# A change to a kernel

A Trainium2 kernel in Tile for eight cores. Each change is traced through the code before it is run; then its result is given, and at the end why.

## The inputs

From the reference program:

~~~python
kernel_name = 'mk_prb_d1_jaxref_r4_7df91a'
_drawn_inputs = setup_float32
def setup_float32(seed: int=0):
    np.random.seed(seed)
    _w = jnp.asarray
    def _L0_attn_setup():
        import math
        import jax, jax.numpy as jnp
        import numpy as np
        IN_F, OUT_F, HID = (1024, 1024, 1024)
        WINDOW, STRIPES = (6, 3)
        def make_sparse_mask(n_in=IN_F, n_out=OUT_F, window=WINDOW, stripes=STRIPES):
            m = np.zeros((n_in, n_out), dtype=np.float32)
            stride = int(math.sqrt(n_in))
            for k in range(stripes):
                ps = stride * k
                for i in range(0, n_in, window):
                    m[ps + i:ps + i + window, i:i + window] = 1.0
            mb = m.astype(bool)
            return jnp.asarray((mb | mb.T).astype(np.float32))
        key = jax.random.key(0)
        k1, k2, k3, k4 = jax.random.split(key, 4)
        scale = 1.0 / math.sqrt(IN_F)
        x = jax.random.normal(k1, (8, 192, IN_F), dtype=jnp.float32)
        w1 = jax.random.normal(k2, (HID, IN_F), dtype=jnp.float32) * scale
        w2 = jax.random.normal(k3, (OUT_F, HID), dtype=jnp.float32) * scale
        b2 = jax.random.normal(k4, (OUT_F,), dtype=jnp.float32) * scale
        return {'x': x, 'w1': w1, 'w2': w2, 'b2': b2, 'sparse_mask': make_sparse_mask()}
    _L0_attn_in = _L0_attn_setup()
    def _L0_ffn_setup():
        import jax, jax.numpy as jnp
        import numpy as np
        E4M3_MAX = 448.0
        E5M2_MAX = 57344.0
        EPS = 1e-12
        IN_FEATURES = 1024
        OUT_FEATURES = 1024
        BATCH, SEQ = (1, 512)
        def _amax_to_scale(amax, fp8_max):
            return fp8_max / jnp.maximum(amax, EPS)
        def _to_fp8_saturated(t, fp8_max, fp8_dtype):
            return jnp.clip(t, -fp8_max, fp8_max).astype(fp8_dtype)
        key = jax.random.key(0)
        kx, kw, kb = jax.random.split(key, 3)
        x = jax.random.normal(kx, (BATCH, SEQ, IN_FEATURES), dtype=jnp.float32)
        weight = jax.random.normal(kw, (OUT_FEATURES, IN_FEATURES), dtype=jnp.float32) * 0.02
        bias = jax.random.normal(kb, (OUT_FEATURES,), dtype=jnp.float32) * 0.02
        return {'x': x, 'weight': weight, 'bias': bias}
    _L0_ffn_in = _L0_ffn_setup()
    _d = {'L0_attn_x': _L0_attn_in['x'], 'L0_attn_w1': _L0_attn_in['w1'], 'L0_attn_w2': _L0_attn_in['w2'], 'L0_attn_b2': _L0_attn_in['b2'], 'L0_attn_sparse_mask': _L0_attn_in['sparse_mask'], 'L0_ffn_weight': _L0_ffn_in['weight'], 'L0_ffn_bias': _L0_ffn_in['bias']}
    _x0 = _d['L0_attn_x']
    _d['L0_attn_x'] = jax.random.normal(jax.random.fold_in(jax.random.key(0), 1), (8, 512, 1024), dtype=_x0.dtype)
    del _x0
    return _d
def setup_float32(seed=0):
    import zlib
    import numpy as np
    out = dict(_drawn_inputs(seed))
    spreads = {}
    factors = {'L0_attn_b2': 4.58, 'L0_ffn_bias': 3.428}
    for name, (base, spread) in spreads.items():
        noise = np.random.default_rng([zlib.crc32(name.encode()), seed]).standard_normal(out[name].shape)
        drawn = base * np.exp(spread * noise) if base else spread * noise
        out[name] = jnp.asarray(drawn.astype(out[name].dtype))
    for name, factor in factors.items():
        out[name] = (out[name] * factor).astype(out[name].dtype)
    return out
def setup_inputs():
    return {k: jnp.asarray(v).astype(jnp.bfloat16) for k, v in setup_float32(0).items()}
~~~

## The kernel

This version passes the check below.

~~~python
from concourse import mybir
from concourse.libnrt import PhysicalAddress, get_dma_mask_from_physical, logical_to_physical_core_id
from concourse.masks import make_identity
F32 = mybir.dt.float32
BF = mybir.dt.bfloat16
ALU = mybir.AluOpType
ACT = mybir.ActivationFunctionType
AX = mybir.AxisListType
CORES = ("core_a", "core_b", "hbm")
C_X = float(2**21 + 1)
C_W = float(2**20 + 1)
def input_shard_spec():
    return {
        "L0_attn_x": (CORES, None, None),
        "L0_attn_w1": (None, "core_a"),
        "L0_attn_w2": (("core_b", "hbm"), None),
        "L0_attn_sparse_mask": ("core_a", ("core_b", "hbm")),
        "L0_ffn_weight": (CORES, None),
    }
def kernel(tc, ins, outs):
    nc = tc.nc
    x_d, w1_d, w2_d = ins["L0_attn_x"], ins["L0_attn_w1"], ins["L0_attn_w2"]
    b2_d, mask_d = ins["L0_attn_b2"], ins["L0_attn_sparse_mask"]
    fw_d, fb_d = ins["L0_ffn_weight"], ins["L0_ffn_bias"]
    out_d = outs[0]
    pieces = [(i, c * 512, 512) for i in range(4) for c in range(2)][:7] + [(3, 512, 256), (3, 768, 256)]
    with (
        tc.sbuf_pool(name="const", bufs=1) as cp,
        tc.sbuf_pool(name="work", bufs=2) as wp,
        tc.psum_pool(name="ptp", bufs=2) as ptp,
        tc.psum_pool(name="pacc", bufs=5) as pacc,
        tc.psum_pool(name="psm", bufs=1) as psm,
        tc.manual_schedule(),
    ):
        fw = cp.tile([128, 1024], BF, name="fw")
        x = [cp.tile([128, 1024], BF, name=f"x{i}") for i in range(4)]
        w2 = cp.tile([128, 2, 1024], BF, name="w2")
        w1 = [cp.tile([128, 2, 512], BF, name=f"w1_{k}") for k in range(4)]
        mask = cp.tile([128, 4, 256], BF, name="mask")
        b2 = cp.tile([1, 1024], BF, name="b2")
        fb = cp.tile([1, 1024], BF, name="fb")
        attn_mine = [cp.tile([128, 256], BF, name=f"attn_mine{i}") for i in range(4)]
        attn_all = [cp.tile([128, 8, 256], BF, name=f"attn_all{i}") for i in range(4)]
        wqT_mine = [cp.tile([128, 2, 128], BF, name=f"wqT_mine{i}") for i in range(4)]
        wqT_all = [cp.tile([128, 8, 2, 128], BF, name=f"wqT_all{i}") for i in range(4)]
        wm_mine = cp.tile([1, 1], F32, name="wm_mine")
        wm_all = cp.tile([1, 8, 1], F32, name="wm_all")
        xm_mine = cp.tile([1, 1], F32, name="xm_mine")
        xm_all = cp.tile([1, 8, 1], F32, name="xm_all")
        o = [cp.tile([128, n], BF, name=f"o{j}") for j, (_, _, n) in enumerate(pieces)]
        o_all = [cp.tile([128, 8, n], BF, name=f"o_all{j}") for j, (_, _, n) in enumerate(pieces)]
        w1v = w1_d[:, :].rearrange("(k p) s -> p k s", p=128)
        def load_x(i):
            nc.sync.dma_start(out=x[i][:], in_=x_d[0, i * 128 : (i + 1) * 128, :])
        nc.sync.dma_start(out=fw[:], in_=fw_d[:, :])
        nc.sync.dma_start(out=w2[:], in_=w2_d[:, :].rearrange("(a p) d -> p a d", p=128))
        load_x(0)
        load_x(1)
        for k in range(4):
            nc.sync.dma_start(out=w1[k][:], in_=w1v[:, 2 * k : 2 * k + 2, :])
        nc.sync.dma_start(out=mask[:], in_=mask_d[:, :].rearrange("(i p) t -> p i t", p=128))
        nc.sync.dma_start(out=b2[:], in_=b2_d[:].rearrange("(o t) -> o t", o=1))
        nc.sync.dma_start(out=fb[:], in_=fb_d[:].rearrange("(o t) -> o t", o=1))
        load_x(2)
        load_x(3)
        warm = cp.tile([128, 512], BF, name="warm")
        nc.vector.memset(warm[:], 0.0)
        dummy = cp.tile([128, 8], BF, name="dummy")
        nc.scalar.activation(out=dummy[:], in_=warm[:, 0:8], func=ACT.Gelu)
        ident = cp.tile([128, 128], F32, name="ident")
        identb = cp.tile([128, 128], BF, name="identb")
        make_identity(nc, ident[:])
        nc.vector.tensor_copy(out=identb[:], in_=ident[:])
        ones = cp.tile([1, 128], F32, name="ones")
        nc.vector.memset(ones[:], 1.0)
        onesb = cp.tile([1, 128], BF, name="onesb")
        nc.vector.memset(onesb[:], 1.0)
        eps = cp.tile([128, 1], F32, name="eps")
        nc.vector.memset(eps[:], 1e-5)
        mhalf = cp.tile([128, 1], F32, name="mhalf")
        nc.vector.memset(mhalf[:], -0.5)
        for r in range(8):
            p = pacc.tile([128, 512], F32, name="acc")
            nc.tensor.matmul(p[:], warm[:, 0:128], warm[:], start=True, stop=True)
        stats = cp.tile([128, 4, 2, 6], F32, name="stats")
        mv = [cp.tile([128, 2], F32, name=f"mv{i}") for i in range(4)]
        rstd = [cp.tile([128, 1], F32, name=f"rstd{i}") for i in range(4)]
        nmr = [cp.tile([128, 1], F32, name=f"nmr{i}") for i in range(4)]
        nm = [cp.tile([128, 1], F32, name=f"nm{i}") for i in range(4)]
        ss = [cp.tile([128, 1], F32, name=f"ss{i}") for i in range(4)]
        fbB = cp.tile([128, 1024], BF, name="fbB")
        xmx = cp.tile([128, 4, 2], F32, name="xmx")
        xmn = cp.tile([128, 4, 2], F32, name="xmn")
        xnT = [cp.tile([128, 8, 128], BF, name=f"xnT{i}") for i in range(4)]
        xqT = [cp.tile([128, 8, 128], BF, name=f"xqT{i}") for i in range(4)]
        def partition_max(col, dst):
            p = psm.tile([128, 128], F32, name="sm")
            nc.tensor.transpose(p[0:1, :], col, ident[:])
            nc.vector.tensor_reduce(out=dst, in_=p[0:1, :], axis=AX.X, op=ALU.max)
        def global_scale(all_, limit, name):
            m = cp.tile([1, 1], F32, name=name + "_m")
            nc.vector.tensor_reduce(out=m[:], in_=all_[:, :, 0], axis=AX.X, op=ALU.max)
            p = psm.tile([128, 128], F32, name="sm")
            nc.tensor.matmul(p[:, 0:1], ones[:], m[:], start=True, stop=True)
            sc = cp.tile([128, 2], F32, name=name + "_s")
            nc.vector.tensor_scalar(out=sc[:, 1:2], in0=p[:, 0:1], scalar1=1e-12, scalar2=1.0 / limit,
                                    op0=ALU.max, op1=ALU.mult)
            nc.vector.reciprocal(out=sc[:, 0:1], in_=sc[:, 1:2])
            return sc
        def rstd_ops(i):
            nc.gpsimd.tensor_tensor(out=rstd[i][:], in0=rstd[i][:], in1=mhalf[:], op=ALU.pow)
            nc.gpsimd.tensor_tensor(out=nmr[i][:], in0=nm[i][:], in1=rstd[i][:], op=ALU.mult)
        def bn(i):
            for h in range(2):
                nc.vector.bn_stats(out=stats[:, i, h, :], in_=x[i][:, h * 512 : (h + 1) * 512])
            nc.vector.bn_aggr(out=mv[i][:], in_=stats[:, i, :, :])
        def bn_end(i):
            nc.vector.tensor_scalar(out=rstd[i][:], in0=mv[i][:, 1:2], scalar1=eps[:], scalar2=None, op0=ALU.add)
            nc.vector.tensor_scalar(out=nm[i][:], in0=mv[i][:, 0:1], scalar1=-1.0, scalar2=None, op0=ALU.mult)
            rstd_ops(i)
        def act_mean(i):
            nc.scalar.activation(out=fbB[:], in_=x[i][:], func=ACT.Identity, scale=-1.0 / 1024.0, accum_out=nm[i][:])
        def act_var(i):
            nc.scalar.activation(out=fbB[:], in_=x[i][:], func=ACT.Square, bias=nm[i][:], accum_out=ss[i][:])
            nc.vector.tensor_scalar(out=rstd[i][:], in0=ss[i][:], scalar1=1.0 / 1024.0, scalar2=eps[:],
                                    op0=ALU.mult, op1=ALU.add)
            rstd_ops(i)
        def fold(i):
            f = {0: x[i], 1: x[i]}
            ops = (ALU.max, ALU.min)
            for n in (512, 256, 128):
                for j in range(2):
                    t = wp.tile([128, n], BF, name=f"f{n}", bufs=2)
                    nc.vector.tensor_tensor(out=t[:], in0=f[j][:, 0:n], in1=f[j][:, n : 2 * n], op=ops[j])
                    f[j] = t
            for j in range(2):
                nc.vector.tensor_reduce(out=xmx[:, i, j : j + 1], in_=f[j][:], axis=AX.X, op=ops[j])
        def fold_norm(i):
            nc.vector.tensor_scalar(out=xmn[:, i, :], in0=xmx[:, i, :], scalar1=nm[i][:],
                                    scalar2=rstd[i][:], op0=ALU.add, op1=ALU.mult)
        xn = {}
        def normalize(i):
            xn[i] = wp.tile([128, 1024], BF, name="q")
            nc.vector.tensor_scalar(out=xn[i][:], in0=x[i][:], scalar1=rstd[i][:], scalar2=nmr[i][:],
                                    op0=ALU.mult, op1=ALU.add)
        def transposes(src):
            p = ptp.tile([128, 8, 128], BF, name="tp")
            for k in range(8):
                nc.tensor.transpose(p[:, k, :], src[:, k * 128 : (k + 1) * 128], identb[:])
            return p
        def transpose8(src, dst):
            p = transposes(src)
            nc.scalar.copy(out=dst, in_=p[:])
        with tc.collective(
            replica_groups=[list(range(8))],
            shared_outs=[t[:] for t in attn_all + wqT_all + [wm_all, xm_all] + o_all],
            sems=10 + len(pieces),
        ) as cc:
            s_wm, s_xm = cc.sems[:2]
            s_attn, s_wq, s_o = cc.sems[2:6], cc.sems[6:10], cc.sems[10:]
            def bcast(dst, src, sem):
                inc = cc.remote_dma_broadcast_einops(dst, src, remote_sem=sem, repeat="R p f -> S p R f")
                cc.wait_inc(sem, inc, acquire=[dst])
            wcol = cp.tile([128, 1], F32, name="wcol")
            nc.vector.tensor_reduce(out=wcol[:], in_=fw[:], axis=AX.X, op=ALU.max, apply_absolute_value=True)
            partition_max(wcol[:], wm_mine[:])
            bcast(wm_all[:], wm_mine[:], s_wm)
            w2T = cp.tile([128, 8, 256], BF, name="w2T")
            for h in range(2):
                transpose8(w2[:, h, :], w2T[:, :, h * 128 : (h + 1) * 128])
            bn(0)
            bn_end(0)
            bn(1)
            bn_end(1)
            normalize(0)
            fold(0)
            normalize(1)
            fold(1)
            pa = [pacc.tile([128, 512], F32, name="acc") for i in range(4)]
            def attn_mm(i, k):
                nc.tensor.matmul(pa[i][:, 0:256], w1[k // 2][:, k % 2, i * 128 : (i + 1) * 128], w2T[:, k, :],
                                 start=(k == 0), stop=(k == 7))
            for k in range(6):
                for i in range(4):
                    attn_mm(i, k)
            for i in range(4):
                for k in range(6, 8):
                    attn_mm(i, k)
            act_mean(2)
            for i in range(4):
                nc.vector.tensor_tensor(out=attn_mine[i][:], in0=pa[i][:, 0:256], in1=mask[:, i, :], op=ALU.mult)
                bcast(attn_all[i][:], attn_mine[i][:], s_attn[i])
            transpose8(xn[0], xnT[0][:])
            ws = global_scale(wm_all, 448.0, "ws")
            wsc = cp.tile([128, 1], F32, name="wsc")
            nc.vector.tensor_scalar(out=wsc[:], in0=ws[:, 0:1], scalar1=C_W, scalar2=None, op0=ALU.mult)
            wt = wp.tile([128, 1024], F32, name="v")
            nc.scalar.activation(out=wt[:], in_=fw[:], func=ACT.Abs, scale=wsc[:])
            act_var(2)
            transpose8(xn[1], xnT[1][:])
            wv = wp.tile([128, 1024], F32, name="v")
            nc.vector.tensor_scalar(out=wv[:], in0=fw[:], scalar1=ws[:, 0:1], scalar2=None, op0=ALU.mult)
            wd = wp.tile([128, 1024], F32, name="d", bufs=1)
            nc.vector.scalar_tensor_tensor(out=wd[:], in0=wt[:], scalar=C_W * 2.0**-6, in1=wv[:], op0=ALU.max, op1=ALU.subtract)
            wq = cp.tile([128, 1024], BF, name="wq")
            nc.vector.scalar_tensor_tensor(out=wq[:], in0=wt[:], scalar=C_W * 2.0**-6, in1=wd[:], op0=ALU.max, op1=ALU.subtract)
            bn(3)
            bn_end(3)
            fold(2)
            fold(3)
            for i in range(4):
                fold_norm(i)
            xcol = cp.tile([128, 1], F32, name="xcol")
            nc.vector.tensor_reduce(out=xcol[:], in_=xmn[:], axis=AX.XY, op=ALU.max, apply_absolute_value=True)
            normalize(2)
            normalize(3)
            g = [cp.tile([128, 2, 512], BF, name=f"g{i}") for i in range(4)]
            xb = [cp.tile([128, 2, 512], F32, name=f"xb{i}") for i in range(4)]
            def y_start(i, c):
                p = pacc.tile([128, 512], F32, name="acc")
                nc.tensor.matmul(p[:], onesb[:], b2[:, c * 512 : (c + 1) * 512], start=True, stop=False)
                return p
            def y_piece(p, i, c, j):
                for a in range(2):
                    nc.tensor.matmul(p[:], xnT[i][:, 4 * a + j, :], attn_all[j][:, a * 4 + 2 * c : a * 4 + 2 * c + 2, :],
                                     start=False, stop=(j == 3 and a == 1))
            def y_end(p, i, c):
                nc.scalar.activation(out=g[i][:, c, :], in_=p[:], func=ACT.Gelu)
            def y(i):
                for c in range(2):
                    p = y_start(i, c)
                    for j in range(4):
                        y_piece(p, i, c, j)
                    y_end(p, i, c)
            py = {(i, c): y_start(i, c) for i in range(2) for c in range(2)}
            def y01(j):
                for i in range(2):
                    for c in range(2):
                        y_piece(py[i, c], i, c, j)
            y01(0)
            y01(1)
            ptw = transposes(wq)
            for m in range(4):
                nc.scalar.copy(out=wqT_mine[m][:], in_=ptw[:, 2 * m : 2 * m + 2, :])
                bcast(wqT_all[m][:].rearrange("p r k n -> p r (k n)"), wqT_mine[m][:].rearrange("p k n -> p (k n)"), s_wq[m])
            y01(2)
            partition_max(xcol[:], xm_mine[:])
            bcast(xm_all[:], xm_mine[:], s_xm)
            transpose8(xn[2], xnT[2][:])
            y01(3)
            for i in range(2):
                for c in range(2):
                    y_end(py[i, c], i, c)
            transpose8(xn[3], xnT[3][:])
            for c in range(2):
                p = pacc.tile([128, 512], F32, name="acc")
                nc.tensor.matmul(p[:], onesb[:], fb[:, c * 512 : (c + 1) * 512], start=True, stop=True)
                nc.scalar.copy(out=fbB[:, c * 512 : (c + 1) * 512], in_=p[:])
            for i in range(4):
                nc.gpsimd.tensor_tensor(out=xb[i][:].rearrange("p c n -> p (c n)"), in0=x[i][:], in1=fbB[:], op=ALU.add)
            y(2)
            xs = global_scale(xm_all, 57344.0, "xs")
            inv = cp.tile([128, 1], F32, name="inv")
            nc.vector.tensor_tensor(out=inv[:], in0=xs[:, 1:2], in1=ws[:, 1:2], op=ALU.mult)
            qa = cp.tile([128, 4], F32, name="qa")
            qb = cp.tile([128, 4], F32, name="qb")
            for i in range(4):
                nc.vector.tensor_scalar(out=qa[:, i : i + 1], in0=rstd[i][:], scalar1=xs[:, 0:1], scalar2=None, op0=ALU.mult)
                nc.vector.tensor_scalar(out=qb[:, i : i + 1], in0=nmr[i][:], scalar1=xs[:, 0:1], scalar2=None, op0=ALU.mult)
            v_, q_ = {}, {}
            def quant_v(i):
                v_[i] = wp.tile([128, 1024], F32, name="v")
                nc.scalar.activation(out=v_[i][:], in_=x[i][:], func=ACT.Identity,
                                     scale=qa[:, i : i + 1], bias=qb[:, i : i + 1])
            def quant(i):
                v = v_[i]
                d = wp.tile([128, 1024], F32, name="d", bufs=1)
                nc.vector.scalar_tensor_tensor(out=d[:], in0=v[:], scalar=C_X, in1=v[:], op0=ALU.mult, op1=ALU.subtract)
                q_[i] = wp.tile([128, 1024], BF, name="q")
                nc.vector.scalar_tensor_tensor(out=q_[i][:], in0=v[:], scalar=C_X, in1=d[:], op0=ALU.mult, op1=ALU.subtract)
            def residual(i):
                for c in range(2):
                    nc.vector.tensor_tensor(out=xb[i][:, c, :], in0=g[i][:, c, :], in1=xb[i][:, c, :], op=ALU.add)
            def ffn(j):
                i, n0, n = pieces[j]
                p = pacc.tile([128, 512], F32, name="acc")
                r0, rn = n0 // 128, n // 128
                for k in range(8):
                    nc.tensor.matmul(p[:, 0:n], xqT[i][:, k, :], wqT_all[k // 2][:, r0 : r0 + rn, k % 2, :],
                                     start=(k == 0), stop=(k == 7))
                nc.vector.scalar_tensor_tensor(out=o[j][:], in0=p[:, 0:n], scalar=inv[:],
                                               in1=xb[i][:].rearrange("p c n -> p (c n)")[:, n0 : n0 + n],
                                               op0=ALU.mult, op1=ALU.add)
            quant_v(0)
            quant_v(1)
            quant(0)
            transpose8(q_[0], xqT[0][:])
            quant(1)
            residual(0)
            quant_v(2)
            ffn(0)
            transpose8(q_[1], xqT[1][:])
            ffn(1)
            quant(2)
            quant_v(3)
            residual(1)
            ffn(2)
            transpose8(q_[2], xqT[2][:])
            ffn(3)
            quant(3)
            y(3)
            residual(2)
            ffn(4)
            transpose8(q_[3], xqT[3][:])
            ffn(5)
            residual(3)
            for j in range(6, len(pieces)):
                ffn(j)
            def store(j, lo, hi, src):
                i, n0, n = pieces[j]
                nc.sync.dma_start(
                    out=out_d[lo:hi, i * 128 : (i + 1) * 128, n0 : n0 + n].rearrange("r p n -> p r n"), in_=src)
            for arm in tc.SwitchCoreId([mybir.EngineType.Pool, mybir.EngineType.SP], n=512):
                rank = arm.logical % 8
                node = arm.node_id_4
                phys = [logical_to_physical_core_id(arm.logical - rank + d, node, trn_type="TRN2") for d in range(8)]
                masks = [get_dma_mask_from_physical(phys[d], phys[0]) for d in range(8)]
                root = PhysicalAddress.from_phys(phys[0])
                for j in range(len(pieces)):
                    if rank:
                        cc.remote_dma(o_all[j][:, rank, :], o[j][:], remote_sem=s_o[j], pid=root.pnc,
                                      routing_id=root.rid, dma_engine_mask=masks[rank])
                    else:
                        store(j, 0, 1, o[j][:].rearrange("p (r n) -> p r n", r=1))
                        cc.wait_inc(s_o[j], sum(m.bit_count() for m in masks[1:]), acquire=[o_all[j][:]])
                        store(j, 1, 8, o_all[j][:, 1:8, :])
~~~

## The check

Each version is built for the chip and then run in the instruction-level simulator with its race detector on. The run must end, and the outputs must be finite and agree with the reference within bounds. A version can fail by a data race, a semaphore race, a deadlock, NaN or inf, wrong values, a read of memory that it has not written, or a refusal by the build. The simulator fills memory that was never written with NaN and refuses most reads of bytes that still belong to an earlier tile. Tile gives a tile its slot at its first write; tiles of one tag take their slots in the order in which the code first writes them, while other ready work may be reordered; a deadlock over slots is found when the kernel is built.

## Change 1, to the kernel above

~~~diff
--- before.py
+++ after.py
@@ -1,4 +1,4 @@
-from concourse import mybir
+from concourse import bass, mybir
 from concourse.libnrt import PhysicalAddress, get_dma_mask_from_physical, logical_to_physical_core_id
 from concourse.masks import make_identity
 F32 = mybir.dt.float32
@@ -13,9 +13,7 @@
     return {
         "L0_attn_x": (CORES, None, None),
         "L0_attn_w1": (None, "core_a"),
-        "L0_attn_w2": (("core_b", "hbm"), None),
-        "L0_attn_sparse_mask": ("core_a", ("core_b", "hbm")),
-        "L0_ffn_weight": (CORES, None),
+        "L0_attn_sparse_mask": ("core_a", None),
     }
 def kernel(tc, ins, outs):
     nc = tc.nc
@@ -23,7 +21,8 @@
     b2_d, mask_d = ins["L0_attn_b2"], ins["L0_attn_sparse_mask"]
     fw_d, fb_d = ins["L0_ffn_weight"], ins["L0_ffn_bias"]
     out_d = outs[0]
-    pieces = [(i, c * 512, 512) for i in range(4) for c in range(2)][:7] + [(3, 512, 256), (3, 768, 256)]
+    pieces = [(0, 0, 512), (1, 0, 512), (0, 512, 512), (2, 0, 512), (1, 512, 512), (3, 0, 512), (2, 512, 512),
+              (3, 512, 256), (3, 768, 256)]
     with (
         tc.sbuf_pool(name="const", bufs=1) as cp,
         tc.sbuf_pool(name="work", bufs=2) as wp,
@@ -36,33 +35,35 @@
         x = [cp.tile([128, 1024], BF, name=f"x{i}") for i in range(4)]
         w2 = cp.tile([128, 2, 1024], BF, name="w2")
         w1 = [cp.tile([128, 2, 512], BF, name=f"w1_{k}") for k in range(4)]
-        mask = cp.tile([128, 4, 256], BF, name="mask")
+        mask = cp.tile([128, 4, 2, 128], BF, name="mask")
         b2 = cp.tile([1, 1024], BF, name="b2")
         fb = cp.tile([1, 1024], BF, name="fb")
-        attn_mine = [cp.tile([128, 256], BF, name=f"attn_mine{i}") for i in range(4)]
-        attn_all = [cp.tile([128, 8, 256], BF, name=f"attn_all{i}") for i in range(4)]
-        wqT_mine = [cp.tile([128, 2, 128], BF, name=f"wqT_mine{i}") for i in range(4)]
-        wqT_all = [cp.tile([128, 8, 2, 128], BF, name=f"wqT_all{i}") for i in range(4)]
+        CI = [(c, m) for c in range(2) for m in range(2)]
+        attn_mine = {cm: cp.tile([128, 2, 128], BF, name=f"attn_mine{cm[0]}{cm[1]}") for cm in CI}
+        attn_all = {cm: cp.tile([128, 8, 2, 128], BF, name=f"attn_all{cm[0]}{cm[1]}") for cm in CI}
+        wqT_mine = {cm: cp.tile([128, 4, 64], BF, name=f"wqT_mine{cm[0]}{cm[1]}") for cm in CI}
+        wqT_all = {cm: cp.tile([128, 8, 4, 64], BF, name=f"wqT_all{cm[0]}{cm[1]}") for cm in CI}
         wm_mine = cp.tile([1, 1], F32, name="wm_mine")
+        wm_copy = cp.tile([1, 1], F32, name="wm_copy")
         wm_all = cp.tile([1, 8, 1], F32, name="wm_all")
         xm_mine = cp.tile([1, 1], F32, name="xm_mine")
         xm_all = cp.tile([1, 8, 1], F32, name="xm_all")
         o = [cp.tile([128, n], BF, name=f"o{j}") for j, (_, _, n) in enumerate(pieces)]
-        o_all = [cp.tile([128, 8, n], BF, name=f"o_all{j}") for j, (_, _, n) in enumerate(pieces)]
+        o_all = [cp.tile([128, 7, n], BF, name=f"o_all{j}") for j, (_, _, n) in enumerate(pieces)]
+        pid = nc.sync.partition_id()
+        quarter = pid % 4
         w1v = w1_d[:, :].rearrange("(k p) s -> p k s", p=128)
-        def load_x(i):
+        maskv = mask_d[:, :].rearrange("(i p) t -> p i t", p=128)
+        for i in range(2):
             nc.sync.dma_start(out=x[i][:], in_=x_d[0, i * 128 : (i + 1) * 128, :])
-        nc.sync.dma_start(out=fw[:], in_=fw_d[:, :])
-        nc.sync.dma_start(out=w2[:], in_=w2_d[:, :].rearrange("(a p) d -> p a d", p=128))
-        load_x(0)
-        load_x(1)
-        for k in range(4):
-            nc.sync.dma_start(out=w1[k][:], in_=w1v[:, 2 * k : 2 * k + 2, :])
-        nc.sync.dma_start(out=mask[:], in_=mask_d[:, :].rearrange("(i p) t -> p i t", p=128))
+        for c in range(2):
+            nc.sync.dma_start(out=fw[c * 64 : (c + 1) * 64, :], in_=fw_d[bass.ds(pid * 64 + c * 512, 64), :])
+        nc.sync.dma_start(out=fb[:], in_=fb_d[:].rearrange("(o t) -> o t", o=1))
         nc.sync.dma_start(out=b2[:], in_=b2_d[:].rearrange("(o t) -> o t", o=1))
-        nc.sync.dma_start(out=fb[:], in_=fb_d[:].rearrange("(o t) -> o t", o=1))
-        load_x(2)
-        load_x(3)
+        for i in range(2, 4):
+            nc.sync.dma_start(out=x[i][:], in_=x_d[0, i * 128 : (i + 1) * 128, :])
+        for c in range(2):
+            nc.sync.dma_start(out=w2[:, c, :], in_=w2_d[bass.ds(quarter * 128 + c * 512, 128), :])
         warm = cp.tile([128, 512], BF, name="warm")
         nc.vector.memset(warm[:], 0.0)
         dummy = cp.tile([128, 8], BF, name="dummy")
@@ -79,28 +80,27 @@
         nc.vector.memset(eps[:], 1e-5)
         mhalf = cp.tile([128, 1], F32, name="mhalf")
         nc.vector.memset(mhalf[:], -0.5)
-        for r in range(8):
-            p = pacc.tile([128, 512], F32, name="acc")
-            nc.tensor.matmul(p[:], warm[:, 0:128], warm[:], start=True, stop=True)
+        def pe_warm(count):
+            p = psm.tile([128, 512], F32, name="sm")
+            for _ in range(count):
+                nc.tensor.matmul(p[:], warm[:, 0:128], warm[:], start=True, stop=True)
         stats = cp.tile([128, 4, 2, 6], F32, name="stats")
         mv = [cp.tile([128, 2], F32, name=f"mv{i}") for i in range(4)]
         rstd = [cp.tile([128, 1], F32, name=f"rstd{i}") for i in range(4)]
+        nm = [cp.tile([128, 1], F32, name=f"nm{i}") for i in range(4)]
         nmr = [cp.tile([128, 1], F32, name=f"nmr{i}") for i in range(4)]
-        nm = [cp.tile([128, 1], F32, name=f"nm{i}") for i in range(4)]
         ss = [cp.tile([128, 1], F32, name=f"ss{i}") for i in range(4)]
-        fbB = cp.tile([128, 1024], BF, name="fbB")
-        xmx = cp.tile([128, 4, 2], F32, name="xmx")
-        xmn = cp.tile([128, 4, 2], F32, name="xmn")
+        xmx = cp.tile([128, 4], F32, name="xmx")
         xnT = [cp.tile([128, 8, 128], BF, name=f"xnT{i}") for i in range(4)]
         xqT = [cp.tile([128, 8, 128], BF, name=f"xqT{i}") for i in range(4)]
         def partition_max(col, dst):
-            p = psm.tile([128, 128], F32, name="sm")
-            nc.tensor.transpose(p[0:1, :], col, ident[:])
-            nc.vector.tensor_reduce(out=dst, in_=p[0:1, :], axis=AX.X, op=ALU.max)
+            p = psm.tile([128, 512], F32, name="sm")
+            nc.tensor.transpose(p[0:1, 0:128], col, ident[:])
+            nc.vector.tensor_reduce(out=dst, in_=p[0:1, 0:128], axis=AX.X, op=ALU.max)
         def global_scale(all_, limit, name):
             m = cp.tile([1, 1], F32, name=name + "_m")
             nc.vector.tensor_reduce(out=m[:], in_=all_[:, :, 0], axis=AX.X, op=ALU.max)
-            p = psm.tile([128, 128], F32, name="sm")
+            p = psm.tile([128, 512], F32, name="sm")
             nc.tensor.matmul(p[:, 0:1], ones[:], m[:], start=True, stop=True)
             sc = cp.tile([128, 2], F32, name=name + "_s")
             nc.vector.tensor_scalar(out=sc[:, 1:2], in0=p[:, 0:1], scalar1=1e-12, scalar2=1.0 / limit,
@@ -114,35 +114,27 @@
             for h in range(2):
                 nc.vector.bn_stats(out=stats[:, i, h, :], in_=x[i][:, h * 512 : (h + 1) * 512])
             nc.vector.bn_aggr(out=mv[i][:], in_=stats[:, i, :, :])
-        def bn_end(i):
             nc.vector.tensor_scalar(out=rstd[i][:], in0=mv[i][:, 1:2], scalar1=eps[:], scalar2=None, op0=ALU.add)
             nc.vector.tensor_scalar(out=nm[i][:], in0=mv[i][:, 0:1], scalar1=-1.0, scalar2=None, op0=ALU.mult)
             rstd_ops(i)
-        def act_mean(i):
-            nc.scalar.activation(out=fbB[:], in_=x[i][:], func=ACT.Identity, scale=-1.0 / 1024.0, accum_out=nm[i][:])
-        def act_var(i):
-            nc.scalar.activation(out=fbB[:], in_=x[i][:], func=ACT.Square, bias=nm[i][:], accum_out=ss[i][:])
-            nc.vector.tensor_scalar(out=rstd[i][:], in0=ss[i][:], scalar1=1.0 / 1024.0, scalar2=eps[:],
+        def act_stats(i):
+            junk = wp.tile([128, 1024], BF, name="q")
+            nc.scalar.activation(out=junk[:], in_=x[i][:], func=ACT.Identity, scale=-1.0 / 1024.0, accum_out=nm[i][:])
+            nc.scalar.activation(out=junk[:], in_=x[i][:], func=ACT.Square, bias=nm[i][:], accum_out=ss[i][:])
+        def act_stats_end(i):
+            nc.gpsimd.tensor_scalar(out=rstd[i][:], in0=ss[i][:], scalar1=1.0 / 1024.0, scalar2=eps[:],
                                     op0=ALU.mult, op1=ALU.add)
             rstd_ops(i)
-        def fold(i):
-            f = {0: x[i], 1: x[i]}
-            ops = (ALU.max, ALU.min)
-            for n in (512, 256, 128):
-                for j in range(2):
-                    t = wp.tile([128, n], BF, name=f"f{n}", bufs=2)
-                    nc.vector.tensor_tensor(out=t[:], in0=f[j][:, 0:n], in1=f[j][:, n : 2 * n], op=ops[j])
-                    f[j] = t
-            for j in range(2):
-                nc.vector.tensor_reduce(out=xmx[:, i, j : j + 1], in_=f[j][:], axis=AX.X, op=ops[j])
-        def fold_norm(i):
-            nc.vector.tensor_scalar(out=xmn[:, i, :], in0=xmx[:, i, :], scalar1=nm[i][:],
-                                    scalar2=rstd[i][:], op0=ALU.add, op1=ALU.mult)
-        xn = {}
+        xf, xn = {}, {}
+        def center(i):
+            xf[i] = wp.tile([128, 1024], F32, name="v")
+            nc.gpsimd.tensor_scalar(out=xf[i][:], in0=x[i][:], scalar1=rstd[i][:], scalar2=nmr[i][:],
+                                    op0=ALU.mult, op1=ALU.add)
+        def absmax(i):
+            nc.vector.tensor_reduce(out=xmx[:, i : i + 1], in_=xf[i][:], axis=AX.X, op=ALU.max, apply_absolute_value=True)
         def normalize(i):
             xn[i] = wp.tile([128, 1024], BF, name="q")
-            nc.vector.tensor_scalar(out=xn[i][:], in0=x[i][:], scalar1=rstd[i][:], scalar2=nmr[i][:],
-                                    op0=ALU.mult, op1=ALU.add)
+            nc.scalar.activation(out=xn[i][:], in_=x[i][:], func=ACT.Identity, scale=rstd[i][:], bias=nmr[i][:])
         def transposes(src):
             p = ptp.tile([128, 8, 128], BF, name="tp")
             for k in range(8):
@@ -153,169 +145,201 @@
             nc.scalar.copy(out=dst, in_=p[:])
         with tc.collective(
             replica_groups=[list(range(8))],
-            shared_outs=[t[:] for t in attn_all + wqT_all + [wm_all, xm_all] + o_all],
+            shared_outs=[t[:] for t in [*attn_all.values(), *wqT_all.values(), wm_all, xm_all, *o_all]],
             sems=10 + len(pieces),
         ) as cc:
             s_wm, s_xm = cc.sems[:2]
-            s_attn, s_wq, s_o = cc.sems[2:6], cc.sems[6:10], cc.sems[10:]
+            s_attn = dict(zip(CI, cc.sems[2:6]))
+            s_wq = dict(zip(CI, cc.sems[6:10]))
+            s_o = cc.sems[10:]
             def bcast(dst, src, sem):
                 inc = cc.remote_dma_broadcast_einops(dst, src, remote_sem=sem, repeat="R p f -> S p R f")
                 cc.wait_inc(sem, inc, acquire=[dst])
+            pe_warm(10)
+            bn(0)
+            bn(1)
             wcol = cp.tile([128, 1], F32, name="wcol")
             nc.vector.tensor_reduce(out=wcol[:], in_=fw[:], axis=AX.X, op=ALU.max, apply_absolute_value=True)
             partition_max(wcol[:], wm_mine[:])
             bcast(wm_all[:], wm_mine[:], s_wm)
+            center(0)
+            nc.sync.dma_start(out=wm_copy[:], in_=wm_mine[:])
+            for k in range(4):
+                nc.sync.dma_start(out=w1[k][:], in_=w1v[:, 2 * k : 2 * k + 2, :])
+            for c in range(2):
+                nc.sync.dma_start(out=mask[:, :, c, :], in_=maskv[:, :, bass.ds(quarter * 128 + c * 512, 128)])
+            act_stats(3)
+            bn(2)
+            center(1)
+            absmax(0)
+            fbB = cp.tile([128, 1024], BF, name="fbB")
+            for c in range(2):
+                p = pacc.tile([128, 512], F32, name="acc")
+                nc.tensor.matmul(p[:], onesb[:], fb[:, c * 512 : (c + 1) * 512], start=True, stop=True)
+                nc.scalar.copy(out=fbB[:, c * 512 : (c + 1) * 512], in_=p[:])
             w2T = cp.tile([128, 8, 256], BF, name="w2T")
             for h in range(2):
                 transpose8(w2[:, h, :], w2T[:, :, h * 128 : (h + 1) * 128])
-            bn(0)
-            bn_end(0)
-            bn(1)
-            bn_end(1)
-            normalize(0)
-            fold(0)
-            normalize(1)
-            fold(1)
+            center(2)
+            absmax(1)
+            act_stats_end(3)
+            center(3)
             pa = [pacc.tile([128, 512], F32, name="acc") for i in range(4)]
             def attn_mm(i, k):
                 nc.tensor.matmul(pa[i][:, 0:256], w1[k // 2][:, k % 2, i * 128 : (i + 1) * 128], w2T[:, k, :],
                                  start=(k == 0), stop=(k == 7))
-            for k in range(6):
+            for k in range(4):
+                for i in range(4):
+                    attn_mm(i, k)
+            ws = global_scale(wm_all, 448.0, "ws")
+            wsc = cp.tile([128, 1], F32, name="wsc")
+            nc.vector.tensor_scalar(out=wsc[:], in0=ws[:, 0:1], scalar1=C_W, scalar2=None, op0=ALU.mult)
+            for k in range(4, 6):
                 for i in range(4):
                     attn_mm(i, k)
             for i in range(4):
                 for k in range(6, 8):
                     attn_mm(i, k)
-            act_mean(2)
-            for i in range(4):
-                nc.vector.tensor_tensor(out=attn_mine[i][:], in0=pa[i][:, 0:256], in1=mask[:, i, :], op=ALU.mult)
-                bcast(attn_all[i][:], attn_mine[i][:], s_attn[i])
+            def attn_out(c):
+                for m in range(2):
+                    for h in range(2):
+                        i = 2 * m + h
+                        nc.vector.tensor_tensor(out=attn_mine[c, m][:, h, :], in0=pa[i][:, c * 128 : (c + 1) * 128],
+                                                in1=mask[:, i, c, :], op=ALU.mult)
+                    bcast(attn_all[c, m][:].rearrange("p r h t -> p r (h t)"),
+                          attn_mine[c, m][:].rearrange("p h t -> p (h t)"), s_attn[c, m])
+            normalize(0)
+            normalize(1)
             transpose8(xn[0], xnT[0][:])
-            ws = global_scale(wm_all, 448.0, "ws")
-            wsc = cp.tile([128, 1], F32, name="wsc")
-            nc.vector.tensor_scalar(out=wsc[:], in0=ws[:, 0:1], scalar1=C_W, scalar2=None, op0=ALU.mult)
+            transpose8(xn[1], xnT[1][:])
+            attn_out(0)
+            absmax(2)
+            absmax(3)
+            xcol = cp.tile([128, 1], F32, name="xcol")
+            nc.vector.tensor_reduce(out=xcol[:], in_=xmx[:], axis=AX.X, op=ALU.max)
+            partition_max(xcol[:], xm_mine[:])
+            bcast(xm_all[:], xm_mine[:], s_xm)
+            attn_out(1)
             wt = wp.tile([128, 1024], F32, name="v")
             nc.scalar.activation(out=wt[:], in_=fw[:], func=ACT.Abs, scale=wsc[:])
-            act_var(2)
-            transpose8(xn[1], xnT[1][:])
             wv = wp.tile([128, 1024], F32, name="v")
             nc.vector.tensor_scalar(out=wv[:], in0=fw[:], scalar1=ws[:, 0:1], scalar2=None, op0=ALU.mult)
             wd = wp.tile([128, 1024], F32, name="d", bufs=1)
             nc.vector.scalar_tensor_tensor(out=wd[:], in0=wt[:], scalar=C_W * 2.0**-6, in1=wv[:], op0=ALU.max, op1=ALU.subtract)
             wq = cp.tile([128, 1024], BF, name="wq")
             nc.vector.scalar_tensor_tensor(out=wq[:], in0=wt[:], scalar=C_W * 2.0**-6, in1=wd[:], op0=ALU.max, op1=ALU.subtract)
-            bn(3)
-            bn_end(3)
-            fold(2)
-            fold(3)
-            for i in range(4):
-                fold_norm(i)
-            xcol = cp.tile([128, 1], F32, name="xcol")
-            nc.vector.tensor_reduce(out=xcol[:], in_=xmn[:], axis=AX.XY, op=ALU.max, apply_absolute_value=True)
-            normalize(2)
-            normalize(3)
             g = [cp.tile([128, 2, 512], BF, name=f"g{i}") for i in range(4)]
             xb = [cp.tile([128, 2, 512], F32, name=f"xb{i}") for i in range(4)]
+            def bias(i, c):
+                cs = slice(c * 512, (c + 1) * 512)
+                nc.gpsimd.tensor_tensor(out=xb[i][:, c, :], in0=x[i][:, cs], in1=fbB[:, cs], op=ALU.add)
             def y_start(i, c):
                 p = pacc.tile([128, 512], F32, name="acc")
                 nc.tensor.matmul(p[:], onesb[:], b2[:, c * 512 : (c + 1) * 512], start=True, stop=False)
                 return p
-            def y_piece(p, i, c, j):
+            def y_piece(p, i, c, m):
                 for a in range(2):
-                    nc.tensor.matmul(p[:], xnT[i][:, 4 * a + j, :], attn_all[j][:, a * 4 + 2 * c : a * 4 + 2 * c + 2, :],
-                                     start=False, stop=(j == 3 and a == 1))
+                    for h in range(2):
+                        nc.tensor.matmul(p[:], xnT[i][:, 4 * a + 2 * m + h, :], attn_all[c, m][:, a * 4 : a * 4 + 4, h, :],
+                                         start=False, stop=(m == 1 and a == 1 and h == 1))
             def y_end(p, i, c):
                 nc.scalar.activation(out=g[i][:, c, :], in_=p[:], func=ACT.Gelu)
-            def y(i):
+            def y(i, c):
+                p = y_start(i, c)
+                for m in range(2):
+                    y_piece(p, i, c, m)
+                y_end(p, i, c)
+            py = [y_start(i, 0) for i in range(2)]
+            for m in range(2):
+                for i in range(2):
+                    y_piece(py[i], i, 0, m)
+            for i in range(2):
+                y_end(py[i], i, 0)
+            normalize(2)
+            normalize(3)
+            transpose8(xn[2], xnT[2][:])
+            transpose8(xn[3], xnT[3][:])
+            y(2, 0)
+            ptw = transposes(wq)
+            for c, m in CI:
+                nc.scalar.copy(out=wqT_mine[c, m][:], in_=ptw[:, 4 * m : 4 * m + 4, c * 64 : (c + 1) * 64])
+                bcast(wqT_all[c, m][:].rearrange("p r k n -> p r (k n)"),
+                      wqT_mine[c, m][:].rearrange("p k n -> p (k n)"), s_wq[c, m])
+            for i in range(4):
                 for c in range(2):
-                    p = y_start(i, c)
-                    for j in range(4):
-                        y_piece(p, i, c, j)
-                    y_end(p, i, c)
-            py = {(i, c): y_start(i, c) for i in range(2) for c in range(2)}
-            def y01(j):
-                for i in range(2):
-                    for c in range(2):
-                        y_piece(py[i, c], i, c, j)
-            y01(0)
-            y01(1)
-            ptw = transposes(wq)
-            for m in range(4):
-                nc.scalar.copy(out=wqT_mine[m][:], in_=ptw[:, 2 * m : 2 * m + 2, :])
-                bcast(wqT_all[m][:].rearrange("p r k n -> p r (k n)"), wqT_mine[m][:].rearrange("p k n -> p (k n)"), s_wq[m])
-            y01(2)
-            partition_max(xcol[:], xm_mine[:])
-            bcast(xm_all[:], xm_mine[:], s_xm)
-            transpose8(xn[2], xnT[2][:])
-            y01(3)
-            for i in range(2):
-                for c in range(2):
-                    y_end(py[i, c], i, c)
-            transpose8(xn[3], xnT[3][:])
-            for c in range(2):
-                p = pacc.tile([128, 512], F32, name="acc")
-                nc.tensor.matmul(p[:], onesb[:], fb[:, c * 512 : (c + 1) * 512], start=True, stop=True)
-                nc.scalar.copy(out=fbB[:, c * 512 : (c + 1) * 512], in_=p[:])
-            for i in range(4):
-                nc.gpsimd.tensor_tensor(out=xb[i][:].rearrange("p c n -> p (c n)"), in0=x[i][:], in1=fbB[:], op=ALU.add)
-            y(2)
+                    bias(i, c)
+            y(3, 0)
             xs = global_scale(xm_all, 57344.0, "xs")
             inv = cp.tile([128, 1], F32, name="inv")
-            nc.vector.tensor_tensor(out=inv[:], in0=xs[:, 1:2], in1=ws[:, 1:2], op=ALU.mult)
             qa = cp.tile([128, 4], F32, name="qa")
             qb = cp.tile([128, 4], F32, name="qb")
-            for i in range(4):
+            def quant_scale(i):
                 nc.vector.tensor_scalar(out=qa[:, i : i + 1], in0=rstd[i][:], scalar1=xs[:, 0:1], scalar2=None, op0=ALU.mult)
                 nc.vector.tensor_scalar(out=qb[:, i : i + 1], in0=nmr[i][:], scalar1=xs[:, 0:1], scalar2=None, op0=ALU.mult)
             v_, q_ = {}, {}
             def quant_v(i):
                 v_[i] = wp.tile([128, 1024], F32, name="v")
-                nc.scalar.activation(out=v_[i][:], in_=x[i][:], func=ACT.Identity,
-                                     scale=qa[:, i : i + 1], bias=qb[:, i : i + 1])
+                if i == 0:
+                    nc.vector.tensor_scalar(out=v_[i][:], in0=x[i][:], scalar1=qa[:, i : i + 1], scalar2=qb[:, i : i + 1],
+                                            op0=ALU.mult, op1=ALU.add)
+                else:
+                    nc.scalar.activation(out=v_[i][:], in_=x[i][:], func=ACT.Identity,
+                                         scale=qa[:, i : i + 1], bias=qb[:, i : i + 1])
             def quant(i):
                 v = v_[i]
                 d = wp.tile([128, 1024], F32, name="d", bufs=1)
                 nc.vector.scalar_tensor_tensor(out=d[:], in0=v[:], scalar=C_X, in1=v[:], op0=ALU.mult, op1=ALU.subtract)
                 q_[i] = wp.tile([128, 1024], BF, name="q")
                 nc.vector.scalar_tensor_tensor(out=q_[i][:], in0=v[:], scalar=C_X, in1=d[:], op0=ALU.mult, op1=ALU.subtract)
-            def residual(i):
-                for c in range(2):
-                    nc.vector.tensor_tensor(out=xb[i][:, c, :], in0=g[i][:, c, :], in1=xb[i][:, c, :], op=ALU.add)
+            def residual(i, c):
+                nc.vector.tensor_tensor(out=xb[i][:, c, :], in0=g[i][:, c, :], in1=xb[i][:, c, :], op=ALU.add)
             def ffn(j):
                 i, n0, n = pieces[j]
                 p = pacc.tile([128, 512], F32, name="acc")
-                r0, rn = n0 // 128, n // 128
+                c, r0, rn = n0 // 512, n0 % 512 // 64, n // 64
                 for k in range(8):
-                    nc.tensor.matmul(p[:, 0:n], xqT[i][:, k, :], wqT_all[k // 2][:, r0 : r0 + rn, k % 2, :],
+                    nc.tensor.matmul(p[:, 0:n], xqT[i][:, k, :], wqT_all[c, k // 4][:, r0 : r0 + rn, k % 4, :],
                                      start=(k == 0), stop=(k == 7))
                 nc.vector.scalar_tensor_tensor(out=o[j][:], in0=p[:, 0:n], scalar=inv[:],
                                                in1=xb[i][:].rearrange("p c n -> p (c n)")[:, n0 : n0 + n],
                                                op0=ALU.mult, op1=ALU.add)
+            quant_scale(0)
             quant_v(0)
+            nc.vector.tensor_tensor(out=inv[:], in0=xs[:, 1:2], in1=ws[:, 1:2], op=ALU.mult)
+            for i in range(1, 4):
+                quant_scale(i)
+            quant(0)
             quant_v(1)
-            quant(0)
             transpose8(q_[0], xqT[0][:])
+            residual(0, 0)
             quant(1)
-            residual(0)
             quant_v(2)
             ffn(0)
             transpose8(q_[1], xqT[1][:])
+            y(0, 1)
+            residual(1, 0)
+            residual(0, 1)
             ffn(1)
             quant(2)
             quant_v(3)
-            residual(1)
             ffn(2)
             transpose8(q_[2], xqT[2][:])
+            y(1, 1)
+            residual(2, 0)
+            residual(1, 1)
             ffn(3)
             quant(3)
-            y(3)
-            residual(2)
             ffn(4)
             transpose8(q_[3], xqT[3][:])
+            y(2, 1)
+            residual(3, 0)
+            residual(2, 1)
             ffn(5)
-            residual(3)
-            for j in range(6, len(pieces)):
-                ffn(j)
+            ffn(6)
+            y(3, 1)
+            residual(3, 1)
+            ffn(7)
+            ffn(8)
             def store(j, lo, hi, src):
                 i, n0, n = pieces[j]
                 nc.sync.dma_start(
@@ -328,9 +352,9 @@
                 root = PhysicalAddress.from_phys(phys[0])
                 for j in range(len(pieces)):
                     if rank:
-                        cc.remote_dma(o_all[j][:, rank, :], o[j][:], remote_sem=s_o[j], pid=root.pnc,
+                        cc.remote_dma(o_all[j][:, rank - 1, :], o[j][:], remote_sem=s_o[j], pid=root.pnc,
                                       routing_id=root.rid, dma_engine_mask=masks[rank])
                     else:
                         store(j, 0, 1, o[j][:].rearrange("p (r n) -> p r n", r=1))
                         cc.wait_inc(s_o[j], sum(m.bit_count() for m in masks[1:]), acquire=[o_all[j][:]])
-                        store(j, 1, 8, o_all[j][:, 1:8, :])
+                        store(j, 1, 8, o_all[j][:])
~~~

### Trace

1. Hunks in order.
 - Import `bass`. The spec leaves `w2` and `ffn_weight` whole, and the mask is split by `core_a` only.
 - `pieces` is reordered.
 - `mask` becomes [128,4,2,128]. `attn_*` and `wqT_*` are keyed by (c,m). `wm_copy` is new, and `o_all` has 7 slots.
 - Loads are reordered and use `pid` and `quarter`.
 - `pe_warm` takes the "sm" bank, now [128,512] F32.
 - `act_stats` takes junk from tag "q". `center` runs on GpSimd into tag "v". The folds go, and `normalize` moves to ScalarE.
 - w1 and mask loads come after `wm_copy`. The fb matmuls move up. attn_out is split by c.
 - y, the quantization and ffn are reordered. Remote output index becomes `rank - 1`.

2. Do the dynamic rows stay in bounds and name the right data? `fw_d[bass.ds(pid * 64 + c * 512, 64), :]`: pid 0, c 0 gives 0..63; pid 3, c 1 gives 704..767; pid 7, c 1 gives 960..1023. fw is whole, so all fit, and the two DMAs fill partitions 0..63 and 64..127. For w2, `quarter * 128 + c * 512` peaks at 896..1023. The mask shard is [512,1024]; `maskv[:, :, bass.ds(...)]` is [128,4,128], the same shape as `mask[:, :, c, :]`. That `pid` equals `arm.logical % 8` with `core_a` slowest is not printed. The passing index `a * 4 + 2 * c` already places core_a at weight 4.

3. Does the attention layout agree at both ends? Rank a*4+q computes rows a*512+i*128 and, through w2T half c, columns c*512+q*128. `attn_out` writes pa[2m+h], columns c*128.., into attn_mine[c,m][:, h, :]. The y matmul reads `attn_all[c, m][:, a * 4 : a * 4 + 4, h, :]`, shape [128,4,128], which is columns c*512..c*512+511 in order. Its stationary block is 4a+2m+h. First trip (m,a,h)=(0,0,0) is block 0; (0,1,1) is block 5; the last, (1,1,1), is block 7 and carries stop. Eight blocks, each once, after the bias matmul with start.

4. Does the weight layout agree? Partition c*64+u of wq is weight row c*512+pid*64+u. `ptw[:, 4 * m : 4 * m + 4, c * 64 : (c + 1) * 64]` is [128,4,64]. ffn reads `wqT_all[c, k // 4][:, r0 : r0 + rn, k % 4, :]`. Piece 0: c=0, ranks 0..7, 512 columns. Piece 7, (3,512,256): c=1, ranks 0..3. Piece 8, (3,768,256): r0=256//64=4, ranks 4..7. The columns match n0.

5. Can tag "v" (two slots) deadlock? Order: xf0, xf1, xf2, xf3, wt, wv, v0..v3. center(2) needs absmax(0), written before it; center(3) needs absmax(1), also before it. wt needs absmax(2) and wv absmax(3), both before `wt`. v0 and v1 follow the wq instruction, the last reader of wt. `quant_v(2)` follows quant(0), and `quant_v(3)` follows quant(1) and precedes quant(3). No wait points forward.

6. Tag "q": junk, xn0, xn1, xn2, xn3, q0..q3. xn1 follows junk, whose users are on ScalarE. xn2 needs the PE transposes of xn0, queued earlier. q2 needs q0 transposed, which precedes `quant(2)`. Tag "d" has one slot, written and read by VectorE in order, with Tile's dependencies between.

7. PSUM: 2 "tp" + 5 "acc" + 1 "sm" fills 8 banks; [128,512] F32 is exactly 2 KiB. Acc slots: fb 0 and 1, then pa in 2, 3, 4, 0, with the ScalarE copies of fb written earlier. py takes 1 and 2; slot 2 waits for attn_out(1), the last reader of pa[0]. Does VectorE reach attn_out(1) without PE's later work? It needs absmax(2), absmax(3) and the xcol transpose on PE, which is queued before y_start. Closed. "sm" goes pe_warm, w max, ws, x max, xs, each read before the next in code.

8. Is there a cycle among the engine queues or across cores? VectorE: absmax(1), the wm_all reduction, attn_out(0), absmax(2). The wm broadcast needs fw, bn and early PE work on every core and no broadcast's result, so all cores send before any needs the result. GpSimd center(3) needs `act_stats_end(3)`, which waits on ScalarE's act_stats(3), near that queue's head. SP stalls at `in_=wm_mine[:]`, but fw was loaded earlier, so w1 and mask follow later. The bias adds sit behind the wq broadcasts, which need no residual.

9. Does each ffn find its addend complete? The pieces read (0,c0), (1,c0), (0,c1), (2,c0), (1,c1), (3,c0), (2,c1), then (3,c1) twice. residual(0,0) precedes ffn(0); residual(1,0) and (0,1) precede ffn(1) and ffn(2); (2,0) and (1,1) precede ffn(3) and ffn(4); (3,0) and (2,1) precede ffn(5) and ffn(6); (3,1) precedes ffn(7). The bias writes xb for all i,c before any residual. Each xqT[i] is transposed before its first piece: 0, 1, 3, 5. `inv` is written before ffn(0).

10. New operands: `center`, the bias adds and act_stats_end use GpSimd on SBUF only, which the Trainium skill's PSUM page requires, since that engine has no PSUM access. ScalarE `normalize` takes [128,1] F32 scale and bias, the form already used by quant_v. act_stats keeps F32 accumulators. VectorE quant_v(0) has two F32 pointer scalars, as the Trainium skill's VectorE page asks of a pair.

11. Is the maximum still right? nmr = nm*rstd, so xf is x*rstd+nmr in F32; its absolute maximum goes through xmx [128,4], all columns written by absmax(0..3). The statistics for x3 use mean then Square with bias nm, the passing method for x2. The rounding constants are unchanged.

12. Output: rank 1 writes slot 0, rank 4 slot 3, rank 7 slot 6; rank 0 stores all seven to rows 1..7. The wait count sums masks[1:], the same seven senders. Semaphores: 2+4+4+9=19=10+9. SBUF loses one eighth of o_all (8 KiB) and the folds, so space shrinks.

13. Remaining doubt: `nc.sync.partition_id()` and its arithmetic inside `bass.ds` are new, and their builder rules are not printed. wm_copy is never read; its DMA only orders SP. The riskiest access is the regrouped attn_all read, closed by the `a * 4 : a * 4 + 4, h` slice matching the writer's (h t) order. No fault was found; the forecast is a pass.

Verdict before the run: it passes the check (chance of passing: 83 in 100).

### Result

The version passed the check.

## Why change 1 passed

A near version read memory that it had not written, or went out of bounds:

~~~text
concourse.bass_interp.WorkerFailure: Worker process crashed during simulation: 1 (exit code 1), 2 (exit code 1), 3 (exit code 1), 4 (exit code 1), 5 (exit code 1), 6 (exit code 1), 7 (exit code 1), 8 (exit code 1)
Worker 1 raised RuntimeError: Attempt to read data for sbuf tensor wm_mine_140 (id: 35) accessed memory that's uninitialized
(The other workers' errors are in this exception's `raised`, and on stderr.)
~~~

From that version to this one:

~~~diff
--- before.py
+++ after.py
@@ -65,9 +65,4 @@
         for c in range(2):
             nc.sync.dma_start(out=w2[:, c, :], in_=w2_d[bass.ds(quarter * 128 + c * 512, 128), :])
-        nc.sync.dma_start(out=wm_copy[:], in_=wm_mine[:])
-        for k in range(4):
-            nc.sync.dma_start(out=w1[k][:], in_=w1v[:, 2 * k : 2 * k + 2, :])
-        for c in range(2):
-            nc.sync.dma_start(out=mask[:, :, c, :], in_=maskv[:, :, bass.ds(quarter * 128 + c * 512, 128)])
         warm = cp.tile([128, 512], BF, name="warm")
         nc.vector.memset(warm[:], 0.0)
@@ -167,6 +162,11 @@
             nc.vector.tensor_reduce(out=wcol[:], in_=fw[:], axis=AX.X, op=ALU.max, apply_absolute_value=True)
             partition_max(wcol[:], wm_mine[:])
+            bcast(wm_all[:], wm_mine[:], s_wm)
             center(0)
-            bcast(wm_all[:], wm_mine[:], s_wm)
+            nc.sync.dma_start(out=wm_copy[:], in_=wm_mine[:])
+            for k in range(4):
+                nc.sync.dma_start(out=w1[k][:], in_=w1v[:, 2 * k : 2 * k + 2, :])
+            for c in range(2):
+                nc.sync.dma_start(out=mask[:, :, c, :], in_=maskv[:, :, bass.ds(quarter * 128 + c * 512, 128)])
             act_stats(3)
             bn(2)
~~~

The place that could most easily have broken is the new `nc.sync.dma_start(out=wm_copy[:], in_=wm_mine[:])`. Nothing uses `wm_copy`; the line only holds the SP queue, so that the `w1` and `mask` loads behind it start late. It works only if the code has already written `wm_mine`.

Here it has: `partition_max(wcol[:], wm_mine[:])` stands above it, and its `tensor_reduce` with `out=dst` writes the tile. Tile builds read-after-write dependencies from the accesses traced so far, so the DMA waits for that write.

In the near version the same DMA stood among the first loads, before `warm` was even filled. No write of `wm_mine` had then been traced, so the read had nothing to wait for. The message names exactly this tile: "sbuf tensor wm_mine_140" "accessed memory that's uninitialized". It does not name the instruction; by elimination the reader is the early DMA, because the only other reader in the code, `bcast(wm_all[:], wm_mine[:], s_wm)`, stood after `partition_max` in both versions. The broadcast's move ahead of `center(0)` therefore does not explain the message.

The rule comes from the message together with Tile's dependency tracking: a read is ordered only behind a write that the code issues before it.

The trace in hindsight. Step 8 came nearest: "SP stalls at `in_=wm_mine[:]`" assumes the wait, but does not quote the line that creates it, `partition_max(wcol[:], wm_mine[:])` above the DMA. Step 13 then calls the `attn_all` read the riskiest access, while the near version failed at `wm_mine`.

Step 7 is false in "each read before the next in code": of the five "sm" tiles, the one in `pe_warm` is read by nothing; the other four are read.

Steps 2 and 13 left open the numbering of `pid` and its use in `bass.ds`. The pass settles both for this build and simulator run. On a chip: not run.

To carry over. When a DMA is added only to hold back its queue, check that the tile it reads is written earlier in the code; under Tile a read placed above the tile's first write gets no dependency on it.
